# LayerNorm inverse standard deviation moved from a Pool power op to a ScalarE square root plus a VectorE reciprocal, with the variance jobs moved to the other PSUM bank ring

A Trainium2 kernel in raw Bass, reviewed for correctness before it was run.

## The reference

~~~python
import numpy as np
import jax
import jax.numpy as jnp
def _softmax(x, axis=-1):
    return jax.nn.softmax(x, axis=axis)
def _gelu(x):
    return jax.nn.gelu(x, approximate=True)
def _silu(x):
    return jax.nn.silu(x)
def _sigmoid(x):
    return jax.nn.sigmoid(x)
def _layernorm(x, axis=-1, eps=1e-05):
    m = jnp.mean(x, axis=axis, keepdims=True)
    v = jnp.var(x, axis=axis, keepdims=True)
    return (x - m) / jnp.sqrt(v + eps)
def _scatter_add(tgt, idx, src, axis=0):
    return tgt.at[idx].add(src)
def _segment_sum(src, seg, n):
    return jax.ops.segment_sum(src, seg, n)
kernel_name = 'mk_vit_tower_d2_tok_img1024_r4_205bd2'
def setup_inputs(seed: int=0):
    np.random.seed(seed)
    _w = jnp.asarray
    def _rec_inputs():
        import jax
        import jax.numpy as jnp
        _rk = jax.random.key(seed)
        x = -0.00016672 + 0.999947 * jax.random.normal(jax.random.fold_in(_rk, 1), (16, 3, 96, 96), jnp.float32)
        return x
    x = _rec_inputs()
    def _L0_tok_setup():
        import jax, jax.numpy as jnp
        import numpy as np
        B, C, H, W = (64, 3, 96, 96)
        P = 16
        HP, WP = (H // P, W // P)
        N = HP * WP
        F = C * P * P
        D = 256
        key = jax.random.key(seed)
        k1, k2, k3, k4, k5 = jax.random.split(key, 5)
        data = jax.random.normal(k1, (B, C, H, W), dtype=jnp.float32)
        lim = 1.0 / np.sqrt(F)
        W_lin = jax.random.uniform(k2, (D, F), minval=-lim, maxval=lim, dtype=jnp.float32)
        b_lin = jax.random.uniform(k3, (D,), minval=-lim, maxval=lim, dtype=jnp.float32)
        class_token = jax.random.normal(k4, (1, 1, D), dtype=jnp.float32)
        position_embeddings = jax.random.normal(k5, (1, N + 1, D), dtype=jnp.float32)
        return {'data': data, 'W_lin': W_lin, 'b_lin': b_lin, 'class_token': class_token, 'position_embeddings': position_embeddings}
    _L0_tok_all = _L0_tok_setup()
    _L0_tok_in = {k: v for k, v in _L0_tok_all.items() if k in ('W_lin', 'b_lin', 'class_token', 'position_embeddings')}
    del _L0_tok_all
    def _L0_attn_setup():
        import jax, jax.numpy as jnp
        import numpy as np
        B, S, DIM, NH = (2, 512, 256, 16)
        HD = DIM // NH
        ROPE_THETA = 10000.0
        def _rope_cos_sin(seq_len, head_dim, dtype):
            inv_freq = 1.0 / ROPE_THETA ** (jnp.arange(0, head_dim, 2, dtype=jnp.float32) / head_dim)
            t = jnp.arange(seq_len, dtype=jnp.float32)
            freqs = jnp.einsum('s,d->sd', t, inv_freq)
            emb = jnp.concatenate([freqs, freqs], axis=-1)
            return (jnp.cos(emb).astype(dtype), jnp.sin(emb).astype(dtype))
        def _rotate_half(x):
            h = x.shape[-1] // 2
            return jnp.concatenate([-x[..., h:], x[..., :h]], axis=-1)
        key = jax.random.key(seed)
        kx, kq, kk, kv, ko = jax.random.split(key, 5)
        w_scale = 0.02
        return {'x': jax.random.normal(kx, (B, S, DIM), jnp.float32), 'Wq': jax.random.normal(kq, (DIM, DIM), jnp.float32) * w_scale, 'Wk': jax.random.normal(kk, (DIM, DIM), jnp.float32) * w_scale, 'Wv': jax.random.normal(kv, (DIM, DIM), jnp.float32) * w_scale, 'Wo': jax.random.normal(ko, (DIM, DIM), jnp.float32) * w_scale}
    _L0_attn_all = _L0_attn_setup()
    _L0_attn_in = {k: v for k, v in _L0_attn_all.items() if k in ('Wq', 'Wk', 'Wv', 'Wo')}
    del _L0_attn_all
    def _L0_ffn_setup():
        import jax, jax.numpy as jnp
        import numpy as np
        B, N, D = (4, 512, 256)
        SPARSITY = 0.01
        key = jax.random.key(seed)
        k1, k2, k3 = jax.random.split(key, 3)
        x = jax.random.normal(k1, (B, N, D), dtype=jnp.float32)
        spatial = jax.random.normal(k2, (D, D), dtype=jnp.float32) * 0.02
        freq = jnp.fft.fft(spatial, axis=-1)
        k = int(D * SPARSITY)
        mag = jnp.abs(freq)
        kth = jax.lax.top_k(mag, k)[0][:, -1:]
        w_sparse = jnp.where(mag >= kth, freq, 0.0 + 0j)
        bias = jax.random.normal(k3, (D,), dtype=jnp.float32) * 0.01
        return {'x': x, 'w_freq_real': jnp.real(w_sparse).astype(jnp.float32), 'w_freq_imag': jnp.imag(w_sparse).astype(jnp.float32), 'bias': bias}
    _L0_ffn_all = _L0_ffn_setup()
    _L0_ffn_in = {k: v for k, v in _L0_ffn_all.items() if k in ('w_freq_real', 'w_freq_imag', 'bias')}
    del _L0_ffn_all
    def _L1_attn_setup():
        import jax, jax.numpy as jnp
        import numpy as np
        B, L, H, I, K, G = (2, 1024, 256, 512, 4, 8)
        EPS = 1e-05
        def _layernorm(x, g, b):
            m = x.mean(-1, keepdims=True)
            v = jnp.var(x, axis=-1, keepdims=True)
            return (x - m) * jax.lax.rsqrt(v + EPS) * g + b
        key = jax.random.key(seed)
        ks = jax.random.split(key, 8)
        s = 0.02
        return {'hidden_states': jax.random.normal(ks[0], (B, L, H), jnp.float32), 'in_proj_w': jax.random.normal(ks[1], (2 * I, H), jnp.float32) * s, 'conv_w': jax.random.normal(ks[2], (I, I // G, K), jnp.float32) * s, 'conv_b': jax.random.normal(ks[3], (I,), jnp.float32) * s, 'ln_g': jnp.ones((I,), jnp.float32), 'ln_b': jnp.zeros((I,), jnp.float32), 'fc_w': jax.random.normal(ks[4], (H, I), jnp.float32) * s, 'fc_b': jnp.zeros((H,), jnp.float32), 'cproj_w': jax.random.normal(ks[5], (I, H), jnp.float32) * s, 'cproj_b': jnp.zeros((I,), jnp.float32), 'out_w': jax.random.normal(ks[6], (H, I), jnp.float32) * s}
    _L1_attn_all = _L1_attn_setup()
    _L1_attn_in = {k: v for k, v in _L1_attn_all.items() if k in ('in_proj_w', 'conv_w', 'conv_b', 'ln_g', 'ln_b', 'fc_w', 'fc_b', 'cproj_w', 'cproj_b', 'out_w')}
    del _L1_attn_all
    def _L1_ffn_setup():
        import jax, jax.numpy as jnp
        import numpy as np
        D_MODEL = 256
        D_HIDDEN = 1024
        NUM_BANKS = 16
        NUM_SELECTED = 2
        key = jax.random.key(seed)
        ks = jax.random.split(key, 7)
        s = 0.02
        return {'tensor': jax.random.normal(ks[0], (4, 256, D_MODEL), dtype=jnp.float32), 'Wr': jax.random.normal(ks[1], (D_MODEL, NUM_BANKS), dtype=jnp.float32) * s, 'br': jnp.zeros((NUM_BANKS,), dtype=jnp.float32), 'W1': jax.random.normal(ks[2], (NUM_BANKS, D_MODEL, D_HIDDEN), dtype=jnp.float32) * s, 'b1': jnp.zeros((NUM_BANKS, D_HIDDEN), dtype=jnp.float32), 'W2': jax.random.normal(ks[3], (NUM_BANKS, D_HIDDEN, D_MODEL), dtype=jnp.float32) * s, 'b2': jnp.zeros((NUM_BANKS, D_MODEL), dtype=jnp.float32)}
    _L1_ffn_all = _L1_ffn_setup()
    _L1_ffn_in = {k: v for k, v in _L1_ffn_all.items() if k in ('Wr', 'br', 'W1', 'b1', 'W2', 'b2')}
    del _L1_ffn_all
    return {'x': x, 'L0_tok_W_lin': _L0_tok_in['W_lin'], 'L0_tok_b_lin': _L0_tok_in['b_lin'], 'L0_tok_class_token': _L0_tok_in['class_token'], 'L0_tok_position_embeddings': _L0_tok_in['position_embeddings'], 'L0_attn_Wq': _L0_attn_in['Wq'], 'L0_attn_Wk': _L0_attn_in['Wk'], 'L0_attn_Wv': _L0_attn_in['Wv'], 'L0_attn_Wo': _L0_attn_in['Wo'], 'L0_ffn_w_freq_real': _L0_ffn_in['w_freq_real'], 'L0_ffn_w_freq_imag': _L0_ffn_in['w_freq_imag'], 'L0_ffn_bias': _L0_ffn_in['bias'], 'L1_attn_in_proj_w': _L1_attn_in['in_proj_w'], 'L1_attn_conv_w': _L1_attn_in['conv_w'], 'L1_attn_conv_b': _L1_attn_in['conv_b'], 'L1_attn_ln_g': _L1_attn_in['ln_g'], 'L1_attn_ln_b': _L1_attn_in['ln_b'], 'L1_attn_fc_w': _L1_attn_in['fc_w'], 'L1_attn_fc_b': _L1_attn_in['fc_b'], 'L1_attn_cproj_w': _L1_attn_in['cproj_w'], 'L1_attn_cproj_b': _L1_attn_in['cproj_b'], 'L1_attn_out_w': _L1_attn_in['out_w'], 'L1_ffn_Wr': _L1_ffn_in['Wr'], 'L1_ffn_br': _L1_ffn_in['br'], 'L1_ffn_W1': _L1_ffn_in['W1'], 'L1_ffn_b1': _L1_ffn_in['b1'], 'L1_ffn_W2': _L1_ffn_in['W2'], 'L1_ffn_b2': _L1_ffn_in['b2']}
def reference(x, L0_tok_W_lin, L0_tok_b_lin, L0_tok_class_token, L0_tok_position_embeddings, L0_attn_Wq, L0_attn_Wk, L0_attn_Wv, L0_attn_Wo, L0_ffn_w_freq_real, L0_ffn_w_freq_imag, L0_ffn_bias, L1_attn_in_proj_w, L1_attn_conv_w, L1_attn_conv_b, L1_attn_ln_g, L1_attn_ln_b, L1_attn_fc_w, L1_attn_fc_b, L1_attn_cproj_w, L1_attn_cproj_b, L1_attn_out_w, L1_ffn_Wr, L1_ffn_br, L1_ffn_W1, L1_ffn_b1, L1_ffn_W2, L1_ffn_b2):
    import jax
    import jax.numpy as jnp
    def _L0_tok_ref(data, W_lin, b_lin, class_token, position_embeddings):
        import jax, jax.numpy as jnp
        import numpy as np
        B, C, H, W = (64, 3, 96, 96)
        P = 16
        HP, WP = (H // P, W // P)
        N = HP * WP
        F = C * P * P
        D = 256
        b = data.shape[0]
        x = data.reshape(b, C, HP, P, WP, P)
        x = x.transpose(0, 2, 4, 1, 3, 5).reshape(b, N, F)
        x = jnp.einsum('bnf,df->bnd', x, W_lin) + b_lin
        cls = jnp.broadcast_to(class_token, (b, 1, D))
        out = jnp.concatenate([cls, x], axis=1) + position_embeddings
        return out
    def _L0_attn_ref(x, Wq, Wk, Wv, Wo):
        import jax, jax.numpy as jnp
        import numpy as np
        B, S, DIM, NH = (2, 512, 256, 16)
        HD = DIM // NH
        ROPE_THETA = 10000.0
        def _rope_cos_sin(seq_len, head_dim, dtype):
            inv_freq = 1.0 / ROPE_THETA ** (jnp.arange(0, head_dim, 2, dtype=jnp.float32) / head_dim)
            t = jnp.arange(seq_len, dtype=jnp.float32)
            freqs = jnp.einsum('s,d->sd', t, inv_freq)
            emb = jnp.concatenate([freqs, freqs], axis=-1)
            return (jnp.cos(emb).astype(dtype), jnp.sin(emb).astype(dtype))
        def _rotate_half(x):
            h = x.shape[-1] // 2
            return jnp.concatenate([-x[..., h:], x[..., :h]], axis=-1)
        Bb, Ss, D = x.shape
        nh, hd = (NH, D // NH)
        scale = hd ** (-0.5)
        def proj(W):
            return (x @ W.T).reshape(Bb, Ss, nh, hd).transpose(0, 2, 1, 3)
        q, k, v = (proj(Wq), proj(Wk), proj(Wv))
        cos, sin = _rope_cos_sin(Ss, hd, x.dtype)
        cos, sin = (cos[None, None], sin[None, None])
        q = q * cos + _rotate_half(q) * sin
        k = k * cos + _rotate_half(k) * sin
        scores = jnp.einsum('bhqd,bhkd->bhqk', q, k) * scale
        causal = jnp.triu(jnp.ones((Ss, Ss), dtype=bool), k=1)
        scores = jnp.where(causal[None, None], -jnp.inf, scores)
        attn = jax.nn.softmax(scores.astype(jnp.float32), axis=-1).astype(x.dtype)
        out = jnp.einsum('bhqk,bhkd->bhqd', attn, v)
        out = out.transpose(0, 2, 1, 3).reshape(Bb, Ss, D)
        return out @ Wo.T
    def _L0_ffn_ref(x, w_freq_real, w_freq_imag, bias):
        import jax, jax.numpy as jnp
        import numpy as np
        B, N, D = (4, 512, 256)
        SPARSITY = 0.01
        w = jax.lax.complex(w_freq_real, w_freq_imag)
        x_freq = jnp.fft.fft(x, axis=-1)
        y_freq = jnp.einsum('bnd,do->bno', x_freq, w)
        y = jnp.real(jnp.fft.ifft(y_freq, axis=-1))
        return y + bias
    def _L1_attn_ref(hidden_states, in_proj_w, conv_w, conv_b, ln_g, ln_b, fc_w, fc_b, cproj_w, cproj_b, out_w):
        import jax, jax.numpy as jnp
        import numpy as np
        B, L, H, I, K, G = (2, 1024, 256, 512, 4, 8)
        EPS = 1e-05
        def _layernorm(x, g, b):
            m = x.mean(-1, keepdims=True)
            v = jnp.var(x, axis=-1, keepdims=True)
            return (x - m) * jax.lax.rsqrt(v + EPS) * g + b
        p = hidden_states @ in_proj_w.T
        h, gate = (p[..., :I], p[..., I:])
        gate = jax.nn.silu(gate)
        hc = jnp.transpose(h, (0, 2, 1))
        conv = jax.lax.conv_general_dilated(hc, conv_w, window_strides=(1,), padding=[(K - 1, 0)], feature_group_count=G, dimension_numbers=('NCH', 'OIH', 'NCH'))
        conv = conv + conv_b[None, :, None]
        h = jnp.transpose(conv, (0, 2, 1)) * gate
        residual = h
        hn = _layernorm(h, ln_g, ln_b)
        m = jax.nn.silu(hn @ fc_w.T + fc_b) @ cproj_w.T + cproj_b
        h = m + residual
        return h @ out_w.T
    def _L1_ffn_ref(tensor, Wr, br, W1, b1, W2, b2):
        import jax, jax.numpy as jnp
        import numpy as np
        D_MODEL = 256
        D_HIDDEN = 1024
        NUM_BANKS = 16
        NUM_SELECTED = 2
        logits = jnp.einsum('bsd,de->bse', tensor, Wr) + br
        probs = jax.nn.softmax(logits, axis=-1)
        topv, topi = jax.lax.top_k(probs, NUM_SELECTED)
        gate = jnp.sum(jax.nn.one_hot(topi, NUM_BANKS, dtype=tensor.dtype) * topv[..., None], axis=-2)
        h = jax.nn.relu(jnp.einsum('bsd,edh->bseh', tensor, W1) + b1)
        y = jnp.einsum('bseh,ehm->bsem', h, W2) + b2
        out = jnp.einsum('bse,bsem->bsm', gate, y)
        return out
    h = _L0_tok_ref(x, L0_tok_W_lin, L0_tok_b_lin, L0_tok_class_token, L0_tok_position_embeddings)
    h = h + _L0_attn_ref(_layernorm(h, axis=-1), L0_attn_Wq, L0_attn_Wk, L0_attn_Wv, L0_attn_Wo)
    h = h + _L0_ffn_ref(_layernorm(h, axis=-1), L0_ffn_w_freq_real, L0_ffn_w_freq_imag, L0_ffn_bias)
    h = h + _L1_attn_ref(_layernorm(h, axis=-1), L1_attn_in_proj_w, L1_attn_conv_w, L1_attn_conv_b, L1_attn_ln_g, L1_attn_ln_b, L1_attn_fc_w, L1_attn_fc_b, L1_attn_cproj_w, L1_attn_cproj_b, L1_attn_out_w)
    h = h + _L1_ffn_ref(_layernorm(h, axis=-1), L1_ffn_Wr, L1_ffn_br, L1_ffn_W1, L1_ffn_b1, L1_ffn_W2, L1_ffn_b2)
    return h
_drawn_inputs = setup_inputs
def setup_inputs(seed=0):
    import zlib
    import numpy as np
    out = dict(_drawn_inputs(seed))
    spreads = {'L1_attn_ln_g': (1.0, 0.6),
     'L1_attn_ln_b': (0.0, 0.8),
     'L1_attn_fc_b': (0.0, 0.8),
     'L1_attn_cproj_b': (0.0, 0.27),
     'L1_ffn_br': (0.0, 0.757),
     'L1_ffn_b1': (0.0, 0.8),
     'L1_ffn_b2': (0.0, 0.789)}
    factors = {'L0_tok_b_lin': 3.079,
     'L0_attn_Wq': 8.0,
     'L0_attn_Wk': 8.0,
     'L0_ffn_bias': 7.513,
     'L1_attn_conv_b': 8.0,
     'L1_ffn_Wr': 3.273,
     'L1_ffn_W1': 4.559,
     'L1_ffn_W2': 3.631}
    for name, (base, spread) in spreads.items():
        noise = np.random.default_rng([zlib.crc32(name.encode()), seed]).standard_normal(out[name].shape)
        drawn = base * np.exp(spread * noise) if base else spread * noise
        out[name] = jnp.asarray(drawn.astype(out[name].dtype))
    for name, factor in factors.items():
        out[name] = (out[name] * factor).astype(out[name].dtype)
    return out
~~~

## The kernel before

This version passed the check below.

Parts that the change does not touch are left out, as marked.

~~~python
import numpy as np
import concourse.bass as bass
from concourse import mybir
from contextlib import ExitStack
F32 = mybir.dt.float32
BF16 = mybir.dt.bfloat16
I32 = mybir.dt.int32
ALU = mybir.AluOpType
ACT = mybir.ActivationFunctionType
AX = mybir.AxisListType
P = 128
IMAGES = 16
SEQ = 37
TOKENS = IMAGES * SEQ
HALF = TOKENS // 2
D = 256
DB = D // P
PATCH = 768
PB = PATCH // P
HEADS = 16
HD = D // HEADS
INNER = 512
IB = INNER // P
TAPS = 4
PADSEQ = SEQ + TAPS - 1
EPS = 1e-5
EXPERTS = 16
HIDDEN = 1024
HB = HIDDEN // P
PAIRS = 2 * TOKENS
OVERFLOW = (PAIRS - EXPERTS) // P
TILES = EXPERTS + OVERFLOW
SLOTS = TILES * P
ROWS = [P, P, P, P, TOKENS - 4 * P]
RT = len(ROWS)
WCOLS = DB * HIDDEN + HB * D + HB
RING = 4
ATT = [(h * HALF + o, n) for h in range(2) for o, n in ((0, 111), (111, 111), (222, 74))]
UNITS = [(t, b) for t in range(len(ATT)) for b in range(4)]
AW = 111
CONST = {}
def _columns():
    at = 0
    for name, n in (("cos", SEQ), ("sin", SEQ), ("headmask", 2), ("ident", P), ("means", P), ("ones", P),
                    ("tri", P), ("attmask", AW), ("tri16", 2 * EXPERTS), ("iota16", EXPERTS),
                    ("expert_base", EXPERTS), ("valid", RT), ("tile_iota", OVERFLOW * EXPERTS)):
        CONST[name] = (at, n)
        at += n
    return at
NCONST = _columns()
VEC = {}
def _vcolumns():
    at = 0
    for name, n in (("ffn_bias", DB), ("conv_b", IB), ("ln_g", IB), ("ln_b", IB), ("fc_b", DB),
                    ("cproj_b", IB)):
        VEC[name] = (at, n)
        at += n
    return at
NVEC = _vcolumns()
def _jobs():
    v, a = [], []
    v += [("spec_a", part, j) for part in range(2) for j in range(DB)]
    v += [("spec_m", d) for d in range(DB)]
    a += [("tok", h, m) for h in range(2) for m in range(DB)]
    def norm(n):
        return [("mean", n, 0), ("mean", n, 1), ("var", n, 0), ("var", n, 1)]
    v += norm(0)
    v += [(x, h, m, r) for h in range(2) for m in range(DB) for x in ("q", "k") for r in range(2)]
    a += [("v", t) for t in range(len(ATT))]
    for u in range(len(UNITS) + 4):
        if u < len(UNITS):
            v.append(("score", u))
        if 0 <= u - 2 < len(UNITS):
            a.append(("pt", u - 2))
        if u >= 4 and (u - 4) % 4 == 3:
            a.append(("ot", (u - 4) // 4))
    v += [("wo", h, m) for h in range(2) for m in range(DB)]
    v += norm(1)
    v += [("ffn", h, m) for h in range(2) for m in range(DB)]
    v += norm(2)
    v += [("inh", h, m) for h in range(2) for m in range(IB)]
    a += [("gate", h, m) for h in range(2) for m in range(IB)]
    v += [("conv", h, m) for h in range(2) for m in range(IB)]
    v += norm(3)
    a += [("fc", h, m) for h in range(2) for m in range(DB)]
    v += [("cproj", h, m) for h in range(2) for m in range(IB)]
    v += [("out", h, m) for h in range(2) for m in range(DB)]
    v += norm(4)
    v += [("logits",), ("pos",), ("offset",), ("gt", 0), ("gt", 1)]
    v += [("b2", t) for t in range(RT)]
    a += [("xrow", t) for t in range(RT)] + [("hrow", t) for t in range(RT)]
    return v, a
VJOBS, AJOBS = _jobs()
VNUM = {k: n for n, k in enumerate(VJOBS)}
ANUM = {k: n for n, k in enumerate(AJOBS)}
VBANKS = ABANKS = 3
def vit_tower_kernel(nc, patches, spec_w, spec_c, tok_w, tok_add, tok_sel, attn_w, consts, vecs,
# ... lines 98 to 100 left out
    with ctx:
        def sb(name, shape, dt=F32):
            return ctx.enter_context(nc.sbuf_tensor(name, shape, dt))
        def sem(name):
            return ctx.enter_context(nc.semaphore(name))
        slot_x = nc.dram_tensor("slot_x", [SLOTS, D], F32).ap()
        slot_y = nc.dram_tensor("slot_y", [SLOTS, D], F32).ap()
# ... lines 108 to 126 left out
        patchm = sb("patchm", [P, PB * TOKENS])
        xpatch = patchm[:, :].rearrange("p (k n) -> p k n", k=PB)
        sc = patchm[0:AW, 0:3 * 4 * AW].rearrange("p (x n) -> p x n", x=3)
        pr = patchm[0:AW, 12 * AW:20 * AW].rearrange("p (x n) -> p x n", x=2)
        prT = patchm[0:AW, 20 * AW:28 * AW].rearrange("p (x n) -> p x n", x=2)
        res = patchm[:, 0:IB * TOKENS].rearrange("p (k n) -> p k n", k=IB)
        base = patchm[:, 0:RT * D].rearrange("p (t c) -> p t c", t=RT)
        xrow = patchm[:, RT * D:2 * RT * D].rearrange("p (t c) -> p t c", t=RT)
        vaug = spec[0:AW, 0:len(ATT) * HEADS * (HD + 1)].rearrange("p (t a d) -> p t a d", t=len(ATT), a=HEADS)
        gate = spec[:, 0:IB * TOKENS].rearrange("p (k n) -> p k n", k=IB)
        hn = gate
        got = spec[:, 0:RT * D].rearrange("p (t c) -> p t c", t=RT)
        got2 = spec[:, RT * D:2 * RT * D].rearrange("p (t c) -> p t c", t=RT)
        keym = sb("keym", [P, 2 * IB * HALF])
        sq = keym[:, :].rearrange("p (h k n) -> p h k n", h=2, k=IB)
        kT = keym[:, :].rearrange("p (k e n) -> p k e n", k=DB, e=2)
        hid = keym[:, 0:2 * HB * P].rearrange("p (x m n) -> p x m n", x=2, m=HB)
        hpad = attnm[:, 0:IB * IMAGES * PADSEQ].rearrange("p (k i s) -> p k i s", k=IB, i=IMAGES)
        hT = sb("hT", [P, DB, TOKENS])
        xn = sb("xn", [P, DB, TOKENS])
        fcs = xn
        cen = sb("cen", [P, IB, TOKENS])
        qT = cen[:, 0:2, :]
        oT = cen[:, 2:4, :]
        veps = sb("veps", [P, 2, HALF])
        rstd = sb("rstd", [P, 2, HALF])
        neghalf = sb("neghalf", [P, HALF])
        spa = sb("spa", [P, 2, DB, D])
        specm = sb("specm", [P, DB, D])
        kr = sb("kr", [P, HALF])
        rot1 = sb("rot1", [P, HALF])
        rot2 = sb("rot2", [P, HALF])
        identb = sb("identb", [P, P], BF16)
        maskb = sb("maskb", [AW, 4, AW], BF16)
        smax = sb("smax", [AW, 3, 4])
        rden = sb("rden", [AW, 2, HEADS])
        onorm = sb("onorm", [AW, 2, D])
        prob = sb("prob", [P, RT, EXPERTS])
        rtmp = sb("rtmp", [P, RT, EXPERTS])
        pick = sb("pick", [P, 2, RT, EXPERTS])
        both = sb("both", [P, RT, EXPERTS])
        gates = sb("gates", [P, RT, EXPERTS])
        slotv = sb("slotv", [P, RT, EXPERTS])
        obase = sb("obase", [P, EXPERTS])
        red = sb("red", [P, 6, RT])
        gsel = sb("gsel", [P, 2, RT])
        slot = sb("slot", [P, 2, RT], I32)
        extra = sb("extra", [EXPERTS, 2])
        count = sb("count", [EXPERTS, 1])
        extrab = sb("extrab", [EXPERTS, P])
        gT = sb("gT", [EXPERTS, TOKENS])
        past = sb("past", [1, OVERFLOW, EXPERTS])
        oexpf = sb("oexpf", [1, OVERFLOW])
        oexp = sb("oexp", [1, OVERFLOW], I32)
        xs = sb("xs", [P, 2, D])
        xsT = sb("xsT", [P, 2, DB, P])
        ysb = sb("ysb", [P, 2, D])
        zeros = ysb[:, 0, :]
        def c(name, rows=P):
            at, n = CONST[name]
            return cst[0:rows, at:at + n]
        def vcol(name, m):
            at, _ = VEC[name]
            return vec[:, at + m:at + m + 1]
        bank = [ctx.enter_context(nc.psum_tensor(f"bank{i}", [P, 512], F32)) for i in range(8)]
        vbank, abank, obank = bank[0:3], bank[3:6], bank[6:8]
        xs_bank, y_banks = [bank[2], bank[5]], obank
        up_banks_a, up_banks_b = [bank[3], bank[4]], [bank[0], bank[1]]
        def vb(key):
            return vbank[VNUM[key] % VBANKS]
        def ab(key):
            return abank[ANUM[key] % ABANKS]
        const_in, spec_in, tok_in, attn_in, rest_in = (
            sem(n) for n in ("const_in", "spec_in", "tok_in", "attn_in", "rest_in"))
        v_full, v_read = sem("v_full"), sem("v_read")
        a_full, a_read = sem("a_full"), sem("a_read")
        squared = sem("squared")
        rstd_ready = sem("rstd_ready")
        xn_ready = sem("xn_ready")
        k_rotated = sem("k_rotated")
        k_split = sem("k_split")
        neghalf_ready = sem("neghalf_ready")
        vaug_ones = sem("vaug_ones")
        hpad_zero = sem("hpad_zero")
        zeros_ready = sem("zeros_ready")
        bf16_consts = sem("bf16_consts")
        q_ready = sem("q_ready")
        probs_ready = sem("probs_ready")
        pv_done = sem("pv_done")
        o_ready = sem("o_ready")
        dve_step = sem("dve_step")
        zeroed = sem("zeroed")
        shifted = sem("shifted")
        exped = sem("exped")
        picked = sem("picked")
        slots_ready = sem("slots_ready")
        scattered = sem("scattered")
        w_in = [sem(f"w_in{i}") for i in range(RING)]
        xs_in = [sem(f"xs_in{i}") for i in range(2)]
        xs_turned = sem("xs_turned")
        xs_copied = sem("xs_copied")
        up_a, up_b = sem("up_a"), sem("up_b")
        relu_a, relu_b = sem("relu_a"), sem("relu_b")
        down = sem("down")
        y_ready = sem("y_ready")
        y_out = [sem(f"y_out{i}") for i in range(2)]
# ... lines 233 to 269 left out
            def rows(j, u):
                sp.dma_start(xs[:, u % 2, :], slot_x[bass.ds((j + 2) * P, P), :]).then_inc(xs_in[u % 2], 16)
            def store(j, u):
                sp.wait_ge(y_ready, j + 1)
                sp.dma_start(slot_y[bass.ds(j * P, P), :], ysb[:, u % 2, :]).then_inc(y_out[u % 2], 16)
            with sp.Fori(0, EXPERTS // RING - 1) as i:
                for u in range(RING):
                    step(i * RING + u, u, i * RING + (u + RING))
                    rows(i * RING + u, u)
                    store(i * RING + u, u)
            sp.wait_ge(slots_ready, 2)
            for j in range(EXPERTS - RING, TILES):
                over = j + RING - EXPERTS
                step(j, j, sp.value_load(oexp[0:1, over:over + 1], min_val=0, max_val=EXPERTS - 1)
                     if over < OVERFLOW else None)
                if j + 2 < TILES:
                    rows(j, j)
                store(j, j)
            for t in range(RT):
                sp.wait_ge(final, t + 1)
                sp.dma_start(out[t * P:t * P + ROWS[t], :], base[0:ROWS[t], t, :]).then_inc(stored, 16)
            sp.wait_ge(stored, 16 * RT)
        @block.gpsimd
        def _(pool):
            nc.gpsimd.memset(neghalf[:, :], -0.5).then_inc(neghalf_ready, 1)
            pool.wait_ge(neghalf_ready, 1)
            pool.wait_ge(v_full, VNUM["spec_m", 1] + 1)
            nc.gpsimd.memset(vaug, 1.0).then_inc(vaug_ones, 1)
            for n in range(5):
                if n == 2:
                    pool.wait_ge(v_full, VNUM["wo", 1, 1] + 1)
                    nc.gpsimd.memset(hpad, 0.0).then_inc(hpad_zero, 1)
                for h in range(2):
                    k = 2 * n + h
                    pool.wait_ge(v_read, VNUM["var", n, h] + 1)
                    if n:
                        pool.wait_ge(xn_ready, k - 1)
                    nc.gpsimd.tensor_tensor(rstd[:, h, :], veps[:, h, :], neghalf[:, :], ALU.pow
                                            ).then_inc(rstd_ready, 1)
            pool.wait_ge(slots_ready, 1)
            pool.wait_ge(zeroed, 16)
            for t in range(RT):
                pool.wait_ge(a_read, ANUM["xrow", t] + 1)
                for k in range(2):
                    nc.gpsimd.indirect_dma_start(
                        out=slot_x, out_offset=bass.IndirectOffsetOnAxis(slot[0:ROWS[t], k, t:t + 1], 0),
                        in_=xrow[0:ROWS[t], t, :], in_offset=None).then_inc(scattered, 16)
            for u in range(2):
                pool.wait_ge(y_out[u], 16 * ((TILES + 1 - u) // 2))
            for t in range(RT):
                for k, g in enumerate((got, got2)):
                    nc.gpsimd.indirect_dma_start(
                        out=g[0:ROWS[t], t, :], out_offset=None, in_=slot_y,
                        in_offset=bass.IndirectOffsetOnAxis(slot[0:ROWS[t], k, t:t + 1], 0)
                    ).then_inc(gathered, 16)
            pool.wait_ge(gathered, 32 * RT)
            pool.wait_ge(stored, 16 * RT)
        @block.tensor
        def _(pe):
            order = {"v": 0, "a": 0}
            def fill(key):
                if key in VNUM:
                    n = VNUM[key]
# ... lines 333 to 340 left out
                if n >= ABANKS:
                    pe.wait_ge(a_read, n - ABANKS + 1)
                return ab(key)
            def linear(key, dst, lhs, rhs, more=None):
                pairs = list(zip(lhs, rhs)) + (more or [])
                for k, (l, r) in enumerate(pairs):
                    mm = nc.tensor.matmul(dst, l, r, start=k == 0, stop=k == len(pairs) - 1)
                mm.then_inc(v_full if key in VNUM else a_full, 1)
            def cols(h):
                return slice(h * HALF, (h + 1) * HALF)
            ident, means = c("ident"), c("means")
            def norm_sums(n, src, blocks, ready):
                for h in range(2):
                    ready(h)
# ... lines 355 to 365 left out
            for part in range(2):
                for j in range(DB):
# ... lines 368 to 370 left out
                    linear(("spec_a", part, j), b[:, 0:D],
                           [w[:, k, js] for w, _ in (first, second) for k in range(DB)],
                           [f[:, k, :] for _, f in (first, second) for k in range(DB)])
            pe.wait_ge(v_read, VNUM["spec_a", 1, 1] + 1)
            for d in range(DB):
                b = fill(("spec_m", d))
# ... lines 377 to 388 left out
            pe.wait_ge(const_in, 16)
            norm_sums(0, hT, DB, lambda h: pe.wait_ge(a_read, ANUM["tok", h, 1] + 1))
            pe.wait_ge(attn_in, 16)
            for h in range(2):
                pe.wait_ge(xn_ready, h + 1)
                for m in range(DB):
                    ms = slice(m * P, (m + 1) * P)
# ... lines 396 to 408 left out
            for u in range(len(UNITS) + 4):
                if u < len(UNITS):
# ... lines 411 to 416 left out
                    for half in range(2):
                        mm = nc.tensor.matmul(
                            b[0:n, 2 * n * half:2 * n * (half + 1)].rearrange("p (a q) -> p a q", a=2),
                            qT[ps, half, c0:c0 + n], kT[ps, half, :, c0:c0 + n],
                            start=False, stop=half == 1)
                    mm.then_inc(v_full, 1)
                if 0 <= u - 2 < len(UNITS):
                    w = u - 2
# ... lines 425 to 431 left out
                if 0 <= u - 3 < len(UNITS):
                    w = u - 3
                    t, pair = UNITS[w]
                    n = ATT[t][1]
                    pe.wait_ge(a_read, ANUM["pt", w] + 1)
                    if pair == 0 and t >= 2:
                        pe.wait_ge(o_ready, t - 1)
# ... lines 439 to 444 left out
                if u >= 4 and (u - 4) % 4 == 3:
# ... lines 446 to 452 left out
                    mm.then_inc(a_full, 1)
            def halves(name, blocks, w, src, depth, ready):
                for h in range(2):
                    ready(h)
                    for m in range(blocks):
                        b = fill((name, h, m))
                        linear((name, h, m), b[:, 0:HALF], [w[:, k, m * P:(m + 1) * P] for k in range(depth)],
                               [src[:, k, cols(h)] for k in range(depth)])
            halves("wo", DB, attnw[:, 5], oT, DB, lambda h: pe.wait_ge(a_read, ANUM["ot", 3 * h + 2] + 1))
            norm_sums(1, hT, DB, lambda h: pe.wait_ge(v_read, VNUM["wo", h, 1] + 1))
            halves("ffn", DB, specm[:, :, :], xn, DB, lambda h: pe.wait_ge(xn_ready, 2 + h + 1))
            norm_sums(2, hT, DB, lambda h: pe.wait_ge(v_read, VNUM["ffn", h, 1] + 1))
            pe.wait_ge(rest_in, 9 * 16)
            for h in range(2):
                pe.wait_ge(xn_ready, 4 + h + 1)
                for part, name in enumerate(("inh", "gate")):
                    for m in range(IB):
# ... lines 470 to 473 left out
            for h in range(2):
                for m in range(IB):
                    b = fill(("conv", h, m))
                    pe.wait_ge(v_read, VNUM["inh", h, m] + 1)
                    linear(("conv", h, m), b[:, 0:HALF].rearrange("p (i s) -> p i s", s=SEQ),
                           [convw[:, m, tap, :] for tap in range(TAPS)],
                           [hpad[:, m, 8 * h:8 * h + 8, tap:tap + SEQ] for tap in range(TAPS)])
            norm_sums(3, res, IB, lambda h: pe.wait_ge(v_read, VNUM["conv", h, 3] + 1))
            halves("fc", DB, fcw, hn, IB, lambda h: pe.wait_ge(xn_ready, 6 + h + 1))
            halves("cproj", IB, cprojw, fcs, DB, lambda h: pe.wait_ge(a_read, ANUM["fc", h, 1] + 1))
            halves("out", DB, outw, cen, IB, lambda h: pe.wait_ge(v_read, VNUM["cproj", h, 3] + 1))
            norm_sums(4, hT, DB, lambda h: pe.wait_ge(v_read, VNUM["out", h, 1] + 1))
            pe.wait_ge(xn_ready, 10)
            b = fill(("logits",))
            for t in range(RT):
# ... lines 489 to 492 left out
                mm = nc.tensor.matmul(b[0:ROWS[t], t * EXPERTS:(t + 1) * EXPERTS], c("ones", 1)[:, 0:ROWS[t]], routerb[:, :], start=False, stop=True)
            mm.then_inc(v_full, 1)
            for name, src in (("xrow", xn), ("hrow", hT)):
                for t in range(RT):
# ... lines 497 to 508 left out
            for t in range(RT):
                mm = nc.tensor.matmul(b[0:EXPERTS, RT * EXPERTS:RT * EXPERTS + 1], both[:, t, :],
                                      c("ones")[:, 0:1], start=t == 0, stop=t == RT - 1)
            mm.then_inc(v_full, 1)
            pe.wait_ge(picked, 2)
            b = fill(("offset",))
            linear(("offset",), b[:, 0:2 * EXPERTS], [extrab[:, :]], [c("tri16", EXPERTS)])
            for g in range(2):
                b = fill(("gt", g))
                for t in ((0, 1, 2, 3), (4,))[g]:
                    mm = nc.tensor.transpose(b[0:EXPERTS, (t % 4) * P:(t % 4 + 1) * P], gates[:, t, :], ident)
                mm.then_inc(v_full, 1)
            for t in range(RT):
                b = fill(("b2", t))
                pe.wait_ge(v_read, VNUM["gt", t // 4] + 1)
                linear(("b2", t), b[0:ROWS[t], 0:D], [gT[:, t * P:t * P + ROWS[t]]], [b2s[:, :]])
            pe.wait_ge(v_read, len(VJOBS))
            pe.wait_ge(a_read, len(AJOBS))
            def turn(w_xs, w_read, u):
                pe.wait_ge(xs_in[u % 2], w_xs)
# ... lines 529 to 561 left out
            up(0, 16, None, None, 0)
            for j in range(1, RING + 1):
                turn(16 * (j // 2 + 1), j - 1 if j >= 2 else None, j)
                downs(j - 1, j - 2 if j >= 3 else None, j - 1)
                up(j, 16 * (j // RING + 1), j - 1 if j >= 2 else None, j - 1 if j >= 2 else None, j)
            with pe.Fori(1, (TILES - 1) // RING) as i:
                for u in range(1, RING + 1):
                    j = i * RING + u
                    turn(i * (RING // 2 * 16) + 16 * (u // 2 + 1), j - 1, u)
                    downs(j - 1, j - 2, u - 1)
                    up(j, i * 16 + 16 * (u // RING + 1), j - 1, j - 1, u)
            downs(TILES - 1, TILES - 2, TILES - 1)
        @block.scalar
        def _(act):
            def take(key):
                act.wait_ge(a_full, ANUM[key] + 1)
                return ab(key)
            def cols(h):
                return slice(h * HALF, (h + 1) * HALF)
            def squares(n, blocks):
                for h in range(2):
                    act.wait_ge(v_read, VNUM["mean", n, h] + 1)
                    nc.scalar.activation(sq[:, h, 0:blocks, :], cen[:, 0:blocks, cols(h)], ACT.Square
                                         ).then_inc(squared, 1)
            for h in range(2):
                for m in range(DB):
                    b = take(("tok", h, m))
                    nc.scalar.activation(hT[:, m, cols(h)], b[:, 0:HALF], ACT.Copy).then_inc(a_read, 1)
            squares(0, DB)
            act.wait_ge(const_in, 16)
            for h in range(2):
                for m in range(DB):
                    act.wait_ge(k_rotated, 2 * h + m + 1)
                    for e in range(2):
                        kk = nc.scalar.activation(kT[:, m, e, cols(h)], kr[:, :], ACT.Copy,
                                                  scale=c("headmask")[:, e:e + 1])
                    kk.then_inc(k_split, 1)
            act.wait_ge(vaug_ones, 1)
            for t, (c0, n) in enumerate(ATT):
                b = take(("v", t))
                nc.scalar.activation(vaug[0:n, t, :, 0:HD], b[0:n, 0:D].rearrange("p (a d) -> p a d", a=HEADS),
                                     ACT.Copy).then_inc(a_read, 1)
            for u in range(len(UNITS) + 4):
                if 0 <= u - 2 < len(UNITS):
                    w = u - 2
                    n = ATT[UNITS[w][0]][1]
                    b = take(("pt", w))
                    if w >= 2:
                        act.wait_ge(pv_done, w - 1)
                    nc.scalar.activation(prT[0:n, w % 2, 0:4 * n], b[0:n, 0:4 * n], ACT.Copy).then_inc(a_read, 1)
                if u < len(UNITS):
                    n = ATT[UNITS[u][0]][1]
                    act.wait_ge(v_read, VNUM["score", u] + 1)
                    nc.scalar.activation(pr[0:n, u % 2, 0:4 * n], sc[0:n, u % 3, 0:4 * n], ACT.Exp,
                                         scale=HD ** -0.5).then_inc(probs_ready, 1)
                if u >= 4 and (u - 4) % 4 == 3:
                    t = (u - 4) // 4
                    c0, n = ATT[t]
                    b = take(("ot", t))
                    nc.scalar.activation(oT[:, :, c0:c0 + n], b[:, 0:2 * n].rearrange("p (m n) -> p m n", m=2),
                                         ACT.Copy).then_inc(a_read, 1)
            squares(1, DB)
            squares(2, DB)
            for h in range(2):
                for m in range(IB):
                    b = take(("gate", h, m))
                    nc.scalar.activation(gate[:, m, cols(h)], b[:, 0:HALF], ACT.Silu).then_inc(a_read, 1)
            squares(3, IB)
            for h in range(2):
                for m in range(DB):
                    b = take(("fc", h, m))
                    nc.scalar.activation(fcs[:, m, cols(h)], b[:, 0:HALF], ACT.Silu, bias=vcol("fc_b", m)
                                         ).then_inc(a_read, 1)
            squares(4, DB)
            act.wait_ge(shifted, 1)
            nc.scalar.activation(rtmp[:, :, :], prob[:, :, :], ACT.Exp).then_inc(exped, 1)
            for name, dst in (("xrow", xrow), ("hrow", base)):
                for t in range(RT):
                    b = take((name, t))
                    nc.scalar.activation(dst[0:ROWS[t], t, :], b[0:ROWS[t], 0:D], ACT.Copy).then_inc(a_read, 1)
            def relu(j, u):
                act.wait_ge(up_a, j + 1)
                for i in range(4):
                    r = nc.scalar.activation(hid[:, u % 2, i, :], up_banks_a[u % 2][:, i * P:(i + 1) * P], ACT.Relu,
                                             bias=wexp[:, u % RING, WCOLS - HB + i:WCOLS - HB + i + 1])
                r.then_inc(relu_a, 1)
            def rows_out(j, w_out, u):
                act.wait_ge(down, j + 1)
                if w_out is not None:
                    act.wait_ge(y_out[u % 2], w_out)
                nc.scalar.activation(ysb[:, u % 2, :], y_banks[u % 2][:, 0:D], ACT.Copy).then_inc(y_ready, 1)
            act.wait_ge(zeroed, 16)
            relu(0, 0)
            for j in range(1, RING + 1):
# ... lines 656 to 659 left out
                    j = i * RING + u
                    rows_out(j - 1, i * (RING // 2 * 16) + 16 * ((u - 1) // 2), u - 1)
                    relu(j, u)
            rows_out(TILES - 1, 16 * ((TILES - 1) // 2), TILES - 1)
        @block.vector
        def _(dve):
            steps = [0]
            def then(ins):
                steps[0] += 1
                ins.then_inc(dve_step, 1)
                dve.wait_ge(dve_step, steps[0])
            def take(key):
                dve.wait_ge(v_full, VNUM[key] + 1)
                return vb(key)
            def cols(h):
                return slice(h * HALF, (h + 1) * HALF)
            def norm(n, x, blocks, dst):
                share = D / (blocks * P)
                for h in range(2):
                    b = take(("mean", n, h))
                    nc.vector.scalar_tensor_tensor(
                        out=cen[:, 0:blocks, cols(h)], in0=b[:, 0:HALF].unsqueeze(1).to_broadcast([P, blocks, HALF]),
                        scalar=-share, in1=x[:, :, cols(h)], op0=ALU.mult, op1=ALU.add).then_inc(v_read, 1)
                for h in range(2):
                    b = take(("var", n, h))
                    nc.vector.tensor_scalar(veps[:, h, :], b[:, 0:HALF], share, EPS, ALU.mult, ALU.add
                                            ).then_inc(v_read, 1)
                for h in range(2):
                    dve.wait_ge(rstd_ready, 2 * n + h + 1)
                    r = nc.vector.tensor_tensor(dst[:, :, cols(h)], cen[:, 0:blocks, cols(h)],
                                                rstd[:, h, :].unsqueeze(1).to_broadcast([P, blocks, HALF]), ALU.mult)
                    if blocks == IB:
                        then(r)
                        for m in range(blocks):
                            r = nc.vector.tensor_scalar(dst[:, m, cols(h)], dst[:, m, cols(h)], vcol("ln_g", m),
                                                        vcol("ln_b", m), ALU.mult, ALU.add)
                    r.then_inc(xn_ready, 1)
            nc.vector.memset(zeros, 0.0).then_inc(zeros_ready, 1)
            then(nc.vector.memset(prob[:, :, :], 0.0))
            dve.wait_ge(const_in, 16)
            nc.vector.tensor_copy(identb[:, :], c("ident")).then_inc(bf16_consts, 1)
            nc.vector.tensor_copy(maskb[:, :, :], c("attmask", AW).unsqueeze(1).to_broadcast([AW, 4, AW])
                                  ).then_inc(bf16_consts, 1)
            for part in range(2):
                for j in range(DB):
                    b = take(("spec_a", part, j))
                    nc.vector.tensor_copy(spa[:, part, j, :], b[:, 0:D]).then_inc(v_read, 1)
            for d in range(DB):
                b = take(("spec_m", d))
                nc.vector.tensor_scalar(specm[:, d, :], b[:, 0:D], 1.0 / D, None, ALU.mult).then_inc(v_read, 1)
            norm(0, hT, DB, xn)
            for h in range(2):
                for m in range(DB):
                    for x in ("q", "k"):
                        if x == "k":
                            dve.wait_ge(q_ready, 2 * h + m + 1)
                        elif 2 * h + m:
                            dve.wait_ge(k_rotated, 2 * h + m)
                        for r, (tmp, table) in enumerate(((rot1, "cos"), (rot2, "sin"))):
                            b = take((x, h, m, r))
                            nc.vector.tensor_tensor(
                                tmp[:, :].rearrange("p (i s) -> p i s", s=SEQ),
                                b[:, 0:HALF].rearrange("p (i s) -> p i s", s=SEQ),
                                c(table).unsqueeze(1).to_broadcast([P, 8, SEQ]), ALU.mult).then_inc(v_read, 1)
                        dve.wait_ge(v_read, VNUM[x, h, m, 1] + 1)
                        if x == "q":
                            nc.vector.tensor_tensor(qT[:, m, cols(h)], rot1[:, :], rot2[:, :], ALU.add
                                                    ).then_inc(q_ready, 1)
                        else:
                            if 2 * h + m:
                                dve.wait_ge(k_split, 2 * h + m)
                            nc.vector.tensor_tensor(kr[:, :], rot1[:, :], rot2[:, :], ALU.add
                                                    ).then_inc(k_rotated, 1)
            for u in range(len(UNITS) + 4):
                if u < len(UNITS):
# ... lines 735 to 738 left out
                    if u >= 3:
                        dve.wait_ge(probs_ready, u - 2)
                    nc.vector.tensor_tensor(sc[0:n, u % 3, 0:4 * n].rearrange("p (a q) -> p a q", a=4), s4,
                                            smax[0:n, u % 3, :].unsqueeze(2).to_broadcast([n, 4, n]), ALU.subtract
                                            ).then_inc(v_read, 1)
                if 0 <= u - 3 < len(UNITS) and UNITS[u - 3][1] == 3:
                    t = UNITS[u - 3][0]
                    n = ATT[t][1]
                    dve.wait_ge(pv_done, u - 2)
                    o = obank[t % 2][0:n, 0:HEADS * (HD + 1)].rearrange("p (a d) -> p a d", a=HEADS)
                    then(nc.vector.reciprocal(rden[0:n, t % 2, :].unsqueeze(2), o[:, :, HD:HD + 1]))
                    if t >= 2:
                        dve.wait_ge(a_full, ANUM["ot", t - 2] + 1)
                    nc.vector.tensor_tensor(onorm[0:n, t % 2, :].rearrange("p (a d) -> p a d", a=HEADS),
                                            o[:, :, 0:HD],
                                            rden[0:n, t % 2, :].unsqueeze(2).to_broadcast([n, HEADS, HD]), ALU.mult
                                            ).then_inc(o_ready, 1)
            def add_to_stream(name, bias):
                for h in range(2):
                    for m in range(DB):
# ... lines 759 to 767 left out
            norm(1, hT, DB, xn)
            dve.wait_ge(rest_in, 9 * 16)
            add_to_stream("ffn", "ffn_bias")
            norm(2, hT, DB, xn)
            dve.wait_ge(hpad_zero, 1)
            for h in range(2):
                for m in range(IB):
# ... lines 775 to 777 left out
            for h in range(2):
                for m in range(IB):
                    b = take(("conv", h, m))
                    dve.wait_ge(a_read, ANUM["gate", h, m] + 1)
                    nc.vector.scalar_tensor_tensor(out=res[:, m, cols(h)], in0=b[:, 0:HALF], scalar=vcol("conv_b", m),
                                                   in1=gate[:, m, cols(h)], op0=ALU.add, op1=ALU.mult
# ... lines 784 to 801 left out
            nc.vector.tensor_copy(prob[0:ROWS[4], 4, :], b[0:ROWS[4], 4 * EXPERTS:5 * EXPERTS]).then_inc(v_read, 1)
            dve.wait_ge(v_read, VNUM["logits",] + 1)
            then(nc.vector.tensor_reduce(red[:, 0, :], pb, AX.X, ALU.max))
            nc.vector.tensor_tensor(pb, pb, each(red[:, 0, :]), ALU.subtract).then_inc(shifted, 1)
            dve.wait_ge(exped, 1)
            then(nc.vector.tensor_reduce(red[:, 1, :], tmp, AX.X, ALU.add))
            then(nc.vector.reciprocal(red[:, 2, :], red[:, 1, :]))
# ... lines 809 to 820 left out
            then(nc.vector.tensor_tensor(both[:, :, :], pick[:, 0, :, :], pick[:, 1, :, :], ALU.add))
            nc.vector.tensor_tensor(both[:, :, :], both[:, :, :], each(c("valid")), ALU.mult).then_inc(picked, 1)
            then(nc.vector.tensor_tensor(gates[:, :, :], pick[:, 0, :, :], each(gsel[:, 0, :]), ALU.mult))
            then(nc.vector.tensor_tensor(tmp, pick[:, 1, :, :], each(gsel[:, 1, :]), ALU.mult))
# ... lines 825 to 827 left out
            nc.vector.tensor_copy(count[:, :], b[0:EXPERTS, RT * EXPERTS:RT * EXPERTS + 1]).then_inc(v_read, 1)
            dve.wait_ge(v_read, VNUM["pos",] + 1)
            then(nc.vector.tensor_scalar(extra[:, 0:1], count[:, :], float(P), None, ALU.is_gt))
            last = (TOKENS - 1) // P
# ... lines 832 to 852 left out
            nc.vector.tensor_copy(slot[:, :, :], red[:, 4:6, :]).then_inc(slots_ready, 1)
            dve.wait_ge(v_read, VNUM["offset",] + 1)
            then(nc.vector.tensor_reduce(oexpf[:, :], past[:, :, :], AX.X, ALU.add))
            then(nc.vector.tensor_scalar(oexpf[:, :], oexpf[:, :], float(EXPERTS - 1), None, ALU.min))
# ... lines 857 to 892 left out
def _constants():
# ... lines 894 to 917 left out
    block["iota16"] = np.tile(e - EXPERTS, (P, 1))
    block["expert_base"] = np.tile(e * P, (P, 1))
    block["valid"] = np.stack([p < r for r in ROWS], 1)
    block["tile_iota"] = np.tile(np.repeat(np.arange(OVERFLOW), EXPERTS), (P, 1))
# ... lines 922 to 932 left out
def kernel(**inputs):
# ... lines 934 to 974 left out
    for name, a in args.items():
        a = _np.ascontiguousarray(a)
        arrays[f"in_{name}"] = a
        aps.append(nc.dram_tensor(f"in_{name}", a.shape, _mybir.dt.from_np(a.dtype), kind="ExternalInput").ap())
    out = nc.dram_tensor("out_0", (TOKENS, D), _mybir.dt.float32, kind="ExternalOutput").ap()
# ... lines 980 to 983 left out
~~~

## The change

The five layer norms should no longer go through Pool. ScalarE reads the variance sums straight from PSUM and computes `Sqrt(scale * var + eps)` into `std`, and VectorE takes the reciprocal before it multiplies. The `("var", n, h)` jobs therefore leave the VectorE bank ring and join the ScalarE ring. Pool keeps only its memsets and the indirect DMAs, and the `neghalf` tile shrinks to a one-column `eps`.

~~~diff
--- before.py
+++ after.py
@@ -62,9 +62,10 @@
     v += [("spec_a", part, j) for part in range(2) for j in range(DB)]
     v += [("spec_m", d) for d in range(DB)]
     a += [("tok", h, m) for h in range(2) for m in range(DB)]
     def norm(n):
-        return [("mean", n, 0), ("mean", n, 1), ("var", n, 0), ("var", n, 1)]
+        a.extend([("var", n, 0), ("var", n, 1)])
+        return [("mean", n, 0), ("mean", n, 1)]
     v += norm(0)
     v += [(x, h, m, r) for h in range(2) for m in range(DB) for x in ("q", "k") for r in range(2)]
     a += [("v", t) for t in range(len(ATT))]
     for u in range(len(UNITS) + 4):
@@ -147,11 +148,11 @@
         fcs = xn
         cen = sb("cen", [P, IB, TOKENS])
         qT = cen[:, 0:2, :]
         oT = cen[:, 2:4, :]
-        veps = sb("veps", [P, 2, HALF])
+        std = sb("std", [P, 2, HALF])
         rstd = sb("rstd", [P, 2, HALF])
-        neghalf = sb("neghalf", [P, HALF])
+        eps = sb("eps", [P, 1])
         spa = sb("spa", [P, 2, DB, D])
         specm = sb("specm", [P, DB, D])
         kr = sb("kr", [P, HALF])
         rot1 = sb("rot1", [P, HALF])
@@ -200,13 +201,12 @@
             sem(n) for n in ("const_in", "spec_in", "tok_in", "attn_in", "rest_in"))
         v_full, v_read = sem("v_full"), sem("v_read")
         a_full, a_read = sem("a_full"), sem("a_read")
         squared = sem("squared")
-        rstd_ready = sem("rstd_ready")
         xn_ready = sem("xn_ready")
         k_rotated = sem("k_rotated")
         k_split = sem("k_split")
-        neghalf_ready = sem("neghalf_ready")
+        eps_ready = sem("eps_ready")
         vaug_ones = sem("vaug_ones")
         hpad_zero = sem("hpad_zero")
         zeros_ready = sem("zeros_ready")
         bf16_consts = sem("bf16_consts")
@@ -290,23 +290,13 @@
                 sp.dma_start(out[t * P:t * P + ROWS[t], :], base[0:ROWS[t], t, :]).then_inc(stored, 16)
             sp.wait_ge(stored, 16 * RT)
         @block.gpsimd
         def _(pool):
-            nc.gpsimd.memset(neghalf[:, :], -0.5).then_inc(neghalf_ready, 1)
-            pool.wait_ge(neghalf_ready, 1)
+            nc.gpsimd.memset(eps[:, :], EPS).then_inc(eps_ready, 1)
             pool.wait_ge(v_full, VNUM["spec_m", 1] + 1)
             nc.gpsimd.memset(vaug, 1.0).then_inc(vaug_ones, 1)
-            for n in range(5):
-                if n == 2:
-                    pool.wait_ge(v_full, VNUM["wo", 1, 1] + 1)
-                    nc.gpsimd.memset(hpad, 0.0).then_inc(hpad_zero, 1)
-                for h in range(2):
-                    k = 2 * n + h
-                    pool.wait_ge(v_read, VNUM["var", n, h] + 1)
-                    if n:
-                        pool.wait_ge(xn_ready, k - 1)
-                    nc.gpsimd.tensor_tensor(rstd[:, h, :], veps[:, h, :], neghalf[:, :], ALU.pow
-                                            ).then_inc(rstd_ready, 1)
+            pool.wait_ge(v_full, VNUM["wo", 1, 1] + 1)
+            nc.gpsimd.memset(hpad, 0.0).then_inc(hpad_zero, 1)
             pool.wait_ge(slots_ready, 1)
             pool.wait_ge(zeroed, 16)
             for t in range(RT):
                 pool.wait_ge(a_read, ANUM["xrow", t] + 1)
@@ -582,12 +572,19 @@
                 for h in range(2):
                     act.wait_ge(v_read, VNUM["mean", n, h] + 1)
                     nc.scalar.activation(sq[:, h, 0:blocks, :], cen[:, 0:blocks, cols(h)], ACT.Square
                                          ).then_inc(squared, 1)
+                for h in range(2):
+                    b = take(("var", n, h))
+                    if n:
+                        act.wait_ge(xn_ready, 2 * n - 1 + h)
+                    nc.scalar.activation(std[:, h, :], b[:, 0:HALF], ACT.Sqrt, bias=eps[:, :],
+                                         scale=D / (blocks * P)).then_inc(a_read, 1)
             for h in range(2):
                 for m in range(DB):
                     b = take(("tok", h, m))
                     nc.scalar.activation(hT[:, m, cols(h)], b[:, 0:HALF], ACT.Copy).then_inc(a_read, 1)
+            act.wait_ge(eps_ready, 1)
             squares(0, DB)
             act.wait_ge(const_in, 16)
             for h in range(2):
                 for m in range(DB):
@@ -680,13 +677,10 @@
                     nc.vector.scalar_tensor_tensor(
                         out=cen[:, 0:blocks, cols(h)], in0=b[:, 0:HALF].unsqueeze(1).to_broadcast([P, blocks, HALF]),
                         scalar=-share, in1=x[:, :, cols(h)], op0=ALU.mult, op1=ALU.add).then_inc(v_read, 1)
                 for h in range(2):
-                    b = take(("var", n, h))
-                    nc.vector.tensor_scalar(veps[:, h, :], b[:, 0:HALF], share, EPS, ALU.mult, ALU.add
-                                            ).then_inc(v_read, 1)
-                for h in range(2):
-                    dve.wait_ge(rstd_ready, 2 * n + h + 1)
+                    dve.wait_ge(a_read, ANUM["var", n, h] + 1)
+                    then(nc.vector.reciprocal(rstd[:, h, :], std[:, h, :]))
                     r = nc.vector.tensor_tensor(dst[:, :, cols(h)], cen[:, 0:blocks, cols(h)],
                                                 rstd[:, h, :].unsqueeze(1).to_broadcast([P, blocks, HALF]), ALU.mult)
                     if blocks == IB:
                         then(r)
~~~

## The check

The check is the build for the chip, then a run in the instruction-level simulator with its race detector on. The run must end, and the outputs must be finite and agree with the reference within bounds. The ways it can end:

A. it passes
B. a data race: two accesses to the same memory (SBUF, PSUM or DRAM) that nothing orders, a PSUM bank conflict among them
C. a semaphore race: a wait that different increments can meet, or an increment or clear that is not ordered with a wait and can change what the wait sees
D. deadlock or hang: instructions wait on each other for ever, whether the build finds the cycle, the simulator stops, or the run times out
E. NaN or inf turns up in an output or on the way
F. wrong values: finite, but they differ from the reference by more than the check allows
G. a read of memory that was never written or still holds another tile's data, or an access out of bounds
H. the build refuses the kernel: no space, an operand or instruction that the hardware rules do not allow, or a check of the builder such as low-precision accumulation
I. the chip stops the program with an error

## The review, before the run

**Job order on the ScalarE ring.** This comes first, because a bank is `ANUM % 3` and every wait is a position in the list. `norm(n)` now calls `a.extend` when `v += norm(n)` runs. The list becomes tok (0–3), var 0 (4–5), v (6–11), the pt/ot mix (12–41), var 1, var 2, gate, var 3, fc, var 4, xrow, hrow: 72 jobs.
- ScalarE consumes in that order: tok, `squares(0, DB)`, v, the unit loop, `squares(1)`, `squares(2)`, gate, `squares(3)`, fc, `squares(4)`, xrow, hrow.
- TensorE's visible sequence of `norm_sums` and `halves` calls gives the same order.
- Each job raises `a_read` once, on ScalarE only, so position and count agree.
- `linear` picks `a_full` for any key outside `VNUM`, so the signal follows the move.

**VectorE ring.** `norm` on VectorE now takes only the two means, matching the shortened list. `VNUM` shifts, but every visible use is by key, and the expert phase starts after `len(VJOBS)` and `len(AJOBS)`.

**Deadlock.**
- var(0,0) is job 4 and needs `a_read` 2; tok supplies it.
- v0, v1 and v2 need 4, 5 and 6: the tok and var 0 reads, all earlier on ScalarE.
- v3 still needs v0 read, exactly as before.
- `squares(n)` waits for the means, then for the var matmuls. Those need only `squared` and bank slots that ScalarE has already released.
- The wait on `xn_ready` concerns the previous norm, which VectorE can finish with what it already has.

**`std` reuse.** ScalarE overwrites `std[:, h, :]` after `act.wait_ge(xn_ready, 2 * n - 1 + h)`. Norm n-1, half h, raises `xn_ready` to 2(n-1)+h+1 = 2n-1+h, and its reciprocal precedes that. The count is exact.

**`std` read and `rstd`.** VectorE waits `a_read >= ANUM["var", n, h] + 1`, then `then(...)` holds the multiply until the reciprocal has finished. The previous multiply's read of `rstd` is ordered through `xn_ready`, ScalarE and `a_read`.

**`cen`.** The multiply reads what VectorE itself wrote. ScalarE waits for both means' `v_read` before any var read, so the `a_read` wait covers that. Later writes of `cen` or `qT` follow both squares for the same reason.

**`sq` and `kT` in `keym`.** ScalarE has taken both var jobs before it writes `kT` or the next squares, so TensorE has finished reading `sq`.

**Pool ordering that was removed.** The `hpad` memset keeps its wait on the last wo matmul. TensorE reached that matmul after the `ot` reads, which follow ScalarE's `v` reads, so readers of `attnm` are covered. VectorE still waits for `hpad_zero`. The scatters keep `slots_ready`, `zeroed` and the xrow wait.

**PSUM.** The Trainium skill's "PSUM — Partial Sum Buffer" says two engines may not touch one bank and quadrant together. The var sums are now written by TensorE and read by ScalarE under `a_full`/`a_read`; VectorE does not read them.

**Initialisation and space.** `eps` is set by Pool and `act.wait_ge(eps_ready, 1)` precedes its first use. A 296-column tile is replaced by one column, so SBUF use falls.

**Numerics.** "ScalarE: Activation LUTs" gives ACTIVATE as func(scale * in + bias), so bias EPS with scale 1 or 0.5 reproduces the old `share` and `EPS`. The argument is at least 1e-5, so neither the root nor the reciprocal breaks down. That page measures up to 58 ULP for sqrt on [1,2), a few parts per million. Only a near-tie in the top-2 router could magnify it, which is unlikely over 592 tokens.

**Least trusted place.** The bodies of `fill` and `norm_sums` are partly left out. A direct `vb` or `VNUM["var", ...]` there would stop the build, but the visible `fill` and `linear` both dispatch on the key.

Chances: A 87%, B 3%, C 1%, D 3%, E 1%, F 2%, G 1%, H 2%, I 0%.

Forecast: A

## The result

The version passed the check.

## Why

The pass shows that the build, the race detector and the comparison accepted the kernel. The reasons below are read from the code. No earlier try of this change and no run with a part left out is shown, so every "would" below is not run.

**One list, three engines.** `norm(n)` extends `a` when `v += norm(n)` is evaluated, so each var pair takes its place among the ScalarE jobs at that point.
- Counted out, the list is tok 0–3, var 0 at 4–5, v 6–11, pt and ot 12–41, var 1 at 42–43, var 2 at 44–45, gate 46–53, var 3 at 54–55, fc 56–59, var 4 at 60–61, xrow 62–66 and hrow 67–71.
- ScalarE takes its jobs in that order, and every take leads to one `a_read`. `ANUM[...] + 1` is therefore a true completion count.
- Had the pairs been appended after the other jobs, ScalarE would have waited at var 0 for a count that includes later jobs of its own. By the printed waits the engines would hang, unless the omitted lines of `fill` check the order and stop the build first.

**Both sides of the move.** `linear` raises `v_full if key in VNUM else a_full`, and `fill` also tests `key in VNUM`. VectorE no longer takes a var key. A leftover `VNUM["var", ...]` would fail with a missing key while the kernel was built.

**`std` from ScalarE to VectorE.** `dve.wait_ge(a_read, ANUM["var", n, h] + 1)` orders the square root before the reciprocal. Without the `+ 1`, norm 0 with h = 0 would wait for only 4, which the tok copies already supply. VectorE could then read `std` before its first write.

**`rstd`.** The reciprocal stands inside `then(...)`, which waits for it to finish before the multiply reads `rstd`. Without that wait no semaphore would order the two.

**`std` used again.** `act.wait_ge(xn_ready, 2 * n - 1 + h)` is the count that norm n-1, half h, reaches: 2(n-1)+h+1. A second path also exists. TensorE waits for both halves' `xn_ready` before the work that leads to the next means, and ScalarE waits for those means' `v_read`. By the printed lines this path alone orders the reuse, so a count set too low need not have shown.

**`eps`.** Pool writes it, and `act.wait_ge(eps_ready, 1)` stands before `squares(0, DB)`, its first use.

**No cycle.** ScalarE now stops inside `squares` until the var sums arrive. Those sums need the squares it has just issued and bank slots it has already released. For job 4 the wait is `a_read` 2, which tok supplies.

**Pool.** The `hpad` memset still waits for the last wo matmul, and the scatters still wait for `slots_ready`, `zeroed` and each xrow copy. None of them relied on the removed power ops.

**Scale.** `D / (blocks * P)` is 1 for two blocks and 0.5 for four, equal to the old `share`. Leaving it out would double the variance term in norm 3 and give wrong values.

**Not settled.** The bodies of `fill` and `norm_sums` are partly omitted, so their exact waits are inferred. The size of the error against its bound, and how near any token came to a tie in the top-2 router, are not shown.

## On a chip

The accuracy of the new square root on silicon stays open: the Trainium skill's "ScalarE: Activation LUTs" gives sqrt a loose generation budget of 65536 ULP and a measured maximum of 58 ULP only for inputs in [1,2), while the variances here are not confined to that range. Whether that could change a close top-2 choice in the router is not shown, and no run on a chip is shown.

## The review in hindsight

The forecast was right. The deciding step was to write out the new ScalarE job list with its numbers and compare it with the order in which ScalarE and TensorE take those jobs. That settled, for the printed lines, the bank reuse and the `a_read` counts, and the separate deadlock argument rests on it. The `std` check, "2(n-1)+h+1 = 2n-1+h", was exact as well.

The review treated the `xn_ready` wait as the thing that protects `std`. It did not mention that the path through TensorE and the means' `v_read` already orders that reuse. The conclusion was not affected.

It was sound to name the partly omitted `fill` and `norm_sums` as the least trusted place. The visible tests on `key in VNUM` gave good grounds to expect them to follow the move, and the pass agrees.

## What to carry to other kernels

When a job moves from one engine's ring of banks to another's, write out both job lists with their indices and compare them with the order in which the producer and each consumer walk them. A wait computed from a list position relies on the semaphore being raised once per job and in list order, so check both. Then check each new hand-over in both directions, first write to read and last read to next write. Where an engine is removed from a chain, check that nothing else leaned on the order it gave.
